# A change to a kernel

A Trainium2 kernel in raw Bass. Each change is traced through the code before it is run; then its result is given, and at the end why.

## The inputs

The reference program's inputs, by name, type and shape:

~~~text
L0_attn_X: float32 [1, 1024, 256]
L0_attn_Wq: float32 [256, 256]
L0_attn_Wk: float32 [256, 64]
L0_attn_Wv: float32 [256, 64]
L0_attn_Wo: float32 [256, 256]
L0_ffn_gate_weight: float32 [16, 256]
L0_ffn_expert_bias: float32 [16]
L0_ffn_gate_proj: float32 [16, 128, 256]
L0_ffn_up_proj: float32 [16, 128, 256]
L0_ffn_down_proj: float32 [16, 256, 128]
L0_ffn_shared_gate: float32 [128, 256]
L0_ffn_shared_up: float32 [128, 256]
L0_ffn_shared_down: float32 [256, 128]
L0_c: float32 [1, 256]
L0_wmod: float32 [256, 1536]
L1_attn_Wq: bfloat16 [4, 256, 256]
L1_attn_bq: bfloat16 [4, 256]
L1_attn_Wk: bfloat16 [4, 256, 256]
L1_attn_bk: bfloat16 [4, 256]
L1_attn_Wv: bfloat16 [4, 256, 256]
L1_attn_bv: bfloat16 [4, 256]
L1_attn_Wo: bfloat16 [4, 256, 256]
L1_attn_bo: bfloat16 [4, 256]
L1_ffn_gate_w: float32 [64, 256]
L1_ffn_gate_bias: float32 [64]
L1_ffn_w1: float32 [64, 64, 256]
L1_ffn_w2: float32 [64, 256, 64]
L1_ffn_shared_up: float32 [256, 256]
L1_ffn_shared_down: float32 [256, 256]
L1_c: float32 [1, 256]
L1_wmod: float32 [256, 1536]
~~~

## The kernel

This version passes the check below. Parts that the changes do not touch are left out, as marked.

~~~python
import concourse.bass as bass
from concourse import mybir
from concourse.alu_op_type import AluOpType as ALU
from contextlib import ExitStack
import numpy as np
F32 = mybir.dt.float32
F32R = mybir.dt.float32r
BF16 = mybir.dt.bfloat16
ACT = mybir.ActivationFunctionType
AX = mybir.AxisListType
P = 128
T = 1024
# ... lines 13 to 15 left out
HALF = 512
# ... lines 17 to 43 left out
        self.ps = ctx.enter_context(nc.psum_tensor("ps", [P, BANKS, HALF], F32))
# ... lines 45 to 61 left out
class Modulation:
# ... lines 63 to 65 left out
        self.nc, self.chip, self.mod, self.c_cols, self.wmod = nc, chip, chip.mods[layer], c_cols, wmod
# ... lines 67 to 88 left out
    def columns(self, dve, bank):
# ... lines 90 to 98 left out
        order.link(nc.vector.tensor_scalar(minus, gates, -1.0, None, ALU.mult))
        order.mark(nc.vector.tensor_scalar(sign, sign, 2.0, -1.0, ALU.mult, ALU.add))
        order.link(nc.vector.tensor_tensor(size, gates, minus, ALU.max))
        order.link(nc.vector.tensor_scalar(size, size, 0.25, None, ALU.max))
        nc.vector.tensor_tensor(gates, sign, size, ALU.mult).then_inc(self.ready, 1)
# ... lines 104 to 136 left out
def norm(nc, chip, tag, layer, shift, scale, beside, mod=None):
    n = f"ln{tag}_"
    with ExitStack() as ctx:
        xn = chip.sb(n + "xn", [P, NJ, D], ctx=ctx)
        hf = chip.sb(n + "hf", [P, 2, HALF], ctx=ctx)
# ... lines 142 to 181 left out
        def _(dve):
# ... lines 183 to 195 left out
            order.link(nc.vector.tensor_tensor(r1[:], r0[:], r0[:], ALU.mult))
            order.link(nc.vector.tensor_tensor(r1[:], r1[:], var[:], ALU.mult))
            order.link(nc.vector.tensor_scalar(r1[:], r1[:], -0.5, 1.5, ALU.mult, ALU.add))
            order.link(nc.vector.tensor_tensor(rstd[:], r0[:], r1[:], ALU.mult))
            nc.vector.scalar_tensor_tensor(nmr[:], mv[:, :, 0], -1.0, rstd[:], ALU.mult, ALU.mult)\
                .then_inc(rstd_ready, 1)
            for j in (2, 3, 6, 7):
                nc.vector.tensor_scalar(xn[:, j, :], chip.ps[:, j // 2, (j % 2) * D:(j % 2 + 1) * D],
                                        mv[:, j, 0:1], rstd[:, j:j + 1], ALU.subtract, ALU.mult)\
# ... lines 205 to 207 left out
            for i in range(NH * NC):
# ... lines 209 to 211 left out
                order.link(nc.vector.tensor_scalar(hf[:, i % 2, :], chip.ps[:, 4 + i, :],
                                                   mod_col(chip, layer, scale, c), mod_col(chip, layer, shift, c),
                                                   ALU.mult, ALU.add))
                nc.vector.tensor_tensor(chip.h_lo[:, c, cols], hf[:, i % 2, :],
                                        chip.h_hi[:, c, cols].bitcast(F32), ALU.subtract)
# ... lines 217 to 243 left out
class Attention0Weights:
# ... lines 245 to 265 left out
    def split(self, pool, repq_r, id_r, ident):
# ... lines 267 to 274 left out
        for k in range(NC):
            order.mark(nc.gpsimd.tensor_tensor(self.wd[1][:, k], wide[k], self.wd[0][:, k].bitcast(F32),
                                               ALU.subtract))
        order.settle()
        nc.gpsimd.tensor_tensor(self.wv[1][:], v, self.wv[0][:].bitcast(F32), ALU.subtract)\
# ... lines 280 to 289 left out
        self.nc, self.chip, self.wo = nc, chip, wo
# ... lines 291 to 305 left out
def attention0_project(nc, chip, att):
    with ExitStack() as ctx:
# ... lines 308 to 323 left out
        def _(dve):
            for n, (t, half) in enumerate(JOBS):
                dve.wait_ge(hi_done, n + 1)
                nc.vector.scalar_tensor_tensor(qT[:, t, half * HALF:(half + 1) * HALF],
                                               hi[:, n % 2, :].bitcast(F32), lane[:, 0:1], chip.ps[:, n % 2, :],
                                               ALU.mult, ALU.add).then_inc(freed, 1)
# ... lines 330 to 338 left out
        def _(act):
            for n, (t, half) in enumerate(JOBS):
# ... lines 341 to 343 left out
                nc.scalar.activation(hi[:, n % 2, :], chip.ps[:, n % 2, :], ACT.Copy).then_inc(hi_done, 1)
# ... lines 345 to 372 left out
def attention0_core(nc, chip, att):
    ps = chip.ps
# ... lines 375 to 379 left out
    SLOTS = 4
    SCALE = float(DH) ** -0.5
    LASTG = KV_HEADS - 1
    with ExitStack() as ctx:
# ... lines 384 to 406 left out
        def is_first(g):
            return isinstance(g, int) and g == 0
        def is_last(g):
            return isinstance(g, int) and g == LASTG
# ... lines 411 to 423 left out
        def _(pe):
# ... lines 425 to 481 left out
            def body(g, par, pair1, pair2):
# ... lines 483 to 492 left out
                for step in range(STEPS):
# ... lines 494 to 500 left out
                    for pair in range(2):
# ... lines 502 to 510 left out
                        elif not is_first(g):
# ... lines 512 to 545 left out
        def _(act):
            def keep_q(dst, sem, done, value, half):
                act.wait_ge(sem, value)
                nc.scalar.activation(dst[:, half * HALF:(half + 1) * HALF], ps[:, TRB, :], ACT.Copy)\
# ... lines 550 to 556 left out
            def values_out(g, qh):
# ... lines 558 to 560 left out
                elif not is_first(g):
                    act.wait_ge(o_turned, g * NH - 1)
                nc.scalar.activation(ot[:, qh, :], ps[:, PVB, :], ACT.Copy).then_inc(o_out, 1)
# ... lines 564 to 586 left out
        def _(dve):
# ... lines 588 to 593 left out
            def negate(base, qh, m4_used):
# ... lines 595 to 600 left out
                nc.vector.tensor_tensor(m4q[:, js, :, M_LO], nm[:, js], m4q[:, js, :, M_HI].bitcast(F32),
                                        ALU.subtract).then_inc(m_ready, 1)
            def outputs(g, qh):
# ... lines 604 to 607 left out
                nc.vector.tensor_tensor(cols.rearrange("p q (h d) -> p q h d", h=GQ), turned[:, :, :, 0:DH],
                                        rinv[:].unsqueeze(3).to_broadcast([P, 4, GQ, DH]), ALU.mult)\
# ... lines 610 to 660 left out
def attention0_output(nc, chip, att):
    with ExitStack() as ctx:
# ... lines 663 to 669 left out
        def _(dve):
# ... lines 671 to 673 left out
            nc.vector.tensor_tensor(w_lo[:], w_raw[:], w_hi[:].bitcast(F32), ALU.subtract).then_inc(w_split, 1)
            for i in range(NH * NC):
# ... lines 676 to 678 left out
                nc.vector.tensor_tensor(chip.h_lo[:, c, cols], chip.ps[:, i, :], chip.h_hi[:, c, cols].bitcast(F32),
                                        ALU.subtract).then_inc(lo_done, 1)
            for i in range(NH * NC):
# ... lines 682 to 684 left out
                nc.vector.scalar_tensor_tensor(chip.xT[:, c, cols], chip.ps[:, 4 + i, :], mod_col(chip, 0, 2, c),
                                               chip.xT[:, c, cols], ALU.mult, ALU.add)
        @block.scalar
        def _(act):
            for i in range(NH * NC):
                half, c = i // NC, i % NC
                act.wait_ge(turned, i + 1)
                nc.scalar.activation(chip.h_hi[:, c, half * HALF:(half + 1) * HALF], chip.ps[:, i, :], ACT.Copy)\
# ... lines 693 to 710 left out
class Router:
# ... lines 712 to 714 left out
        self.nc, self.chip, self.sources, E, G = nc, chip, (gate_w, gate_b, tri), n_experts, n_groups
# ... lines 716 to 732 left out
    def load(self, sp):
        gate_w, gate_b, tri = self.sources
        E, G = self.E, self.G
# ... lines 736 to 738 left out
    def split(self, pool):
# ... lines 740 to 742 left out
        self.nc.gpsimd.tensor_tensor(self.lo[:], self.raw[:], self.hi[:].bitcast(F32), ALU.subtract)\
            .then_inc(self.w_split, 1)
    def logits(self, pe):
        chip, E = self.chip, self.E
# ... lines 747 to 764 left out
    def choose(self, dve, between):
# ... lines 766 to 790 left out
        other = gsum[:].unsqueeze(2).to_broadcast([P, NJ, G, G])
        own = gsum[:].unsqueeze(3).to_broadcast([P, NJ, G, G])
        order.mark(tt(cmp_a[:], other, own, ALU.is_gt))
        order.link(tt(cmp_b[:], other, own, ALU.is_ge))
        order.link(tt(cmp_b[:], cmp_b[:], tri_t[:].unsqueeze(1).to_broadcast([P, NJ, G, G]), ALU.mult))
# ... lines 796 to 800 left out
        order.link(ts(gfill[:], gmask[:], BIG, -BIG, ALU.mult, ALU.add))
        m4 = masked[:].rearrange("p j (g e) -> p (j g) e", g=G)
        wide = [P, JG, ES]
        order.link(tt(m4, b, gmask[:].rearrange("p j g -> p (j g)").unsqueeze(2).to_broadcast(wide), ALU.mult))
# ... lines 805 to 816 left out
        order.link(tt(masked[:], masked[:], score[:], ALU.mult))
# ... lines 818 to 820 left out
        order.link(ts(winv[:], winv[:], scaling, None, ALU.mult))
        between()
        order.link(tt(masked[:], masked[:], winv[:].unsqueeze(2).to_broadcast([P, NJ, E]), ALU.mult))
        order.link(nc.vector.tensor_copy(cw[:, :, 0:E], masked[:]))
        order.link(tt(cw[:, :, 64:64 + E], masked[:], cw[:, :, 0:E].bitcast(F32), ALU.subtract))
        nc.vector.tensor_copy(winv[:], wsum[:]).then_inc(self.cw_ready, 1)
    def keep(self, dve):
        for half in range(NH):
            dve.wait_ge(self.turned, half + 1)
            self.nc.vector.tensor_copy(self.cwT[:, half * HALF:(half + 1) * HALF],
                                       self.chip.ps[:, self.TURN_BANK + half, :]).then_inc(self.ready, 1)
class Experts:
    loaded = False
    SLOTS = 3
    def __init__(self, nc, chip, ctx, tag, source, gated, n_plain, e2):
        self.nc, self.source, self.gated, self.n_plain, self.e2 = nc, source, gated, n_plain, e2
        self.n_units = source.shape[0]
        self.ups = 2 if gated else 1
        self.wup = self.ups * NC * P
        wall = self.wup + D
        n = f"e{tag}_"
        self.raw = [chip.sb(f"{n}raw{i}", [P, wall], ctx=ctx) for i in range(self.SLOTS)]
        self.w_hi = [chip.sb(f"{n}wh{i}", [P, wall], F32R, ctx) for i in range(self.SLOTS)]
        self.w_lo = [chip.sb(f"{n}wl{i}", [P, wall], F32R, ctx) for i in range(self.SLOTS)]
        self.pick = [chip.sb(f"{n}pk{i}", [P, P], F32R, ctx) for i in range(self.SLOTS)]
        self.e2_t = chip.sb(n + "e2", [P, 64], ctx=ctx)
        self.zero = chip.sb(n + "zero", [P, 1], ctx=ctx)
        self.w_in = [chip.sem(f"{n}win{i}") for i in range(self.SLOTS)]
        self.e2_in, self.w_split, self.down_mm, self.order_sem = (chip.sem(n + s) for s in ("e2", "ws", "dm", "po"))
        self.loops = (self.n_units - self.SLOTS) // self.SLOTS
    def first_units(self, body):
        for e in range(self.SLOTS):
            body(e, e, 0, e < self.n_plain)
    def later_units(self, eng, body):
        with eng.Fori(0, self.loops) as i:
            for u in range(self.SLOTS):
                body(i * self.SLOTS + (self.SLOTS + u), u, i + 1, False)
        for e in range(self.SLOTS * (self.loops + 1), self.n_units):
            body(e, e % self.SLOTS, e // self.SLOTS, False)
    def units(self, eng, body):
        self.first_units(body)
        self.later_units(eng, body)
    def load_unit(self, sp, e, slot, before):
        if not (isinstance(before, int) and before == 0):
            sp.wait_ge(self.w_split, e - (self.SLOTS - 1))
        sp.dma_start(self.raw[slot][:], self.source[e]).then_inc(self.w_in[slot], 16)
    def split_unit(self, pool, order, e, slot, before, plain):
        nc, n_plain = self.nc, self.n_plain
        raw, w_hi, w_lo, pick = self.raw[slot], self.w_hi[slot], self.w_lo[slot], self.pick[slot]
        order.done = e + 1 if plain else e * 2 + (1 - n_plain) if n_plain <= 1 else e * 2 - (n_plain - 1)
        if not (isinstance(before, int) and before == 0):
            pool.wait_ge(self.down_mm, e * 2 - (2 * self.SLOTS - 2))
        pool.wait_ge(self.w_in[slot], before * 16 + 16)
        def keep(dst, src, zeros):
            order.link(nc.gpsimd.tensor_tensor(dst, src, zeros, ALU.add))
        keep(w_hi[:], raw[:], self.zero[:].to_broadcast(list(raw.shape)))
        if self.gated and not plain:
            keep(pick[:], self.e2_t[:, bass.ds(e - n_plain, 1)].to_broadcast([P, P]), self.zero[:].to_broadcast([P, P]))
        elif not plain:
            keep(pick[:].rearrange("p (a b) -> p a b", a=2),
                 self.e2_t[:, bass.ds(e * 2 - 2 * n_plain, 2)].unsqueeze(2).to_broadcast([P, 2, 64]),
                 self.zero[:].unsqueeze(2).to_broadcast([P, 2, 64]))
        nc.gpsimd.tensor_tensor(w_lo[:], raw[:], w_hi[:].bitcast(F32), ALU.subtract).then_inc(self.w_split, 1)
        pool.wait_ge(self.w_split, e + 1)
    def load(self, sp):
        sp.dma_start(self.e2_t[:], self.e2).then_inc(self.e2_in, 16)
        self.first_units(lambda e, slot, before, plain: self.load_unit(sp, e, slot, before))
    def split(self, pool):
        order = Order(pool, self.order_sem)
        order.link(self.nc.gpsimd.memset(self.zero[:], 0.0))
        pool.wait_ge(self.e2_in, 16)
        self.first_units(lambda e, slot, before, plain: self.split_unit(pool, order, e, slot, before, plain))
def experts(nc, chip, tag, exp, layer, router, mod=None):
    NP, cwT = exp.n_plain, router.cwT
    gated, n_units, UPS, WUP, WSLOTS, units = exp.gated, exp.n_units, exp.ups, exp.wup, exp.SLOTS, exp.units
    w_hi, w_lo, pick, w_split, down_mm = exp.w_hi, exp.w_lo, exp.pick, exp.w_split, exp.down_mm
    n = f"e{tag}_"
    with ExitStack() as ctx:
        a = chip.sb(n + "a", [P, 2, HALF], ctx=ctx)
        t = chip.sb(n + "t", [P, 2, HALF], ctx=ctx)
        hf = chip.sb(n + "hf", [P, 2, HALF], ctx=ctx)
        hh = chip.sb(n + "hh", [P, 2, HALF], F32R, ctx)
        hl = chip.sb(n + "hl", [P, 2, HALF], F32R, ctx)
        first_mm, up_mm, pick_mm, a_done, t_done, hf_done, hh_done, hl_done = (
            chip.sem(n + s) for s in ("fm", "um", "bm", "a", "t", "hf", "hh", "hl"))
        block = ctx.enter_context(nc.Block())
        def first(e):
            return isinstance(e, int) and e == 0
        @block.sync
        def _(sp):
# ... lines 911 to 916 stand in the diff
        def up_bank(half):
            return 5 if gated else 4 + half
        def pick_bank(half):
            return 6 if gated else 6 + half
        @block.tensor
        def _(pe):
            def up(e, par, half, plain):
                cols = slice(half * HALF, (half + 1) * HALF)
                u = e * 2 + half
                now = not first(e)
                for m in range(UPS):
                    bank = 4 if gated and m == 0 else up_bank(half)
                    if gated:
                        if now or half:
                            pe.wait_ge(a_done if m == 0 else t_done, u)
                    elif now:
                        pe.wait_ge(a_done, u - 1)
                    three_parts(chip.ps[:, bank, :], nc,
                                lambda k: w_hi[par][:, (m * NC + k) * P:(m * NC + k + 1) * P],
                                lambda k: w_lo[par][:, (m * NC + k) * P:(m * NC + k + 1) * P],
                                lambda k: chip.h_hi[:, k, cols], lambda k: chip.h_lo[:, k, cols],
                                range(NC)).then_inc(first_mm if m == 0 else up_mm, 1)
                if isinstance(e, int) and e == NP and half == 0:
                    if mod:
                        mod.products(pe, router.TURN_BANK)
                        pe.wait_ge(mod.ready, 1)
                    router.turn(pe)
# ... lines 944 to 950 stand in the diff
                pe.wait_ge(hl_done, e * 2 + (half + 1))
                for c in range(NC):
                    for r, (w, h) in enumerate(((w_hi, hh), (w_hi, hl), (w_lo, hh))):
                        mm = nc.tensor.matmul(chip.ps[:, c * NH + half, :],
                                              w[par][:, WUP + c * P:WUP + (c + 1) * P], h[:, half, :],
                                              start=(first(e) and r == 0), stop=(last and r == 2),
                                              skip_group_check=True)
                mm.then_inc(down_mm, 1)
            def body(e, par, before, plain):
                pe.wait_ge(w_split, e + 1)
                for half in range(2):
                    up(e, par, half, plain)
                    if not first(e):
                        down(e - 1, (par - 1) % WSLOTS, half, False)
            router.logits(pe)
            units(pe, body)
            for half in range(2):
                down(n_units - 1, (n_units - 1) % WSLOTS, half, True)
        @block.scalar
        def _(act):
            def body(e, par, before, plain):
                for half in range(2):
                    u = e * 2 + half
                    bank = 4 if gated else 4 + half
                    act.wait_ge(first_mm, u + 1)
                    if not first(e):
# ... lines 977 to 982 stand in the diff
                    nc.scalar.activation(hh[:, half, :], hf[:, half, :], ACT.Copy).then_inc(hh_done, 1)
            if mod:
                mod.activate(act)
            chip.warm_up(ACT.Sigmoid)
            router.scores(act)
            if gated:
                chip.warm_up(ACT.Silu)
# ... lines 990 to 1047 stand in the diff
                dve.wait_ge(down_mm, 2 * n_units - 1 + half)
                for c in range(NC):
                    cols = slice(half * HALF, (half + 1) * HALF)
                    nc.vector.scalar_tensor_tensor(chip.xT[:, c, cols], chip.ps[:, c * NH + half, :],
                                                   mod_col(chip, layer, 5, c), chip.xT[:, c, cols], ALU.mult, ALU.add)
class Attention1Weights:
    loaded = False
    SCALE = float(D) ** -0.5
    def __init__(self, nc, chip, ctx, matrices, biases):
        self.nc, self.matrices, self.biases = nc, matrices, biases
        self.raw = chip.sb("b_wraw", [P, 4, NC, D], BF16, ctx)
        self.b_raw = chip.sb("b_braw", [P, 4, LAYERS, NC], BF16, ctx)
        self.w = chip.sb("b_w", [P, 4, NC, D], F32R, ctx)
        self.w_in, self.wo_in, self.b_in, self.w_ready, self.order_sem = (
            chip.sem("b_" + s) for s in ("win", "woin", "bin", "wok", "sord"))
    def load_qkv(self, sp, i):
        for n in range(3):
            sp.dma_start(self.raw[:, n], self.matrices[n][i].rearrange("(k p) n -> p k n", p=P))\
                .then_inc(self.w_in, 16)
    def load_o(self, sp, i):
        sp.dma_start(self.raw[:, 3], self.matrices[3][i].rearrange("(k p) n -> p k n", p=P)).then_inc(self.wo_in, 16)
    def load(self, sp):
        self.load_qkv(sp, 0)
        for n, m in enumerate(self.biases):
            sp.dma_start(self.b_raw[:, n], m.rearrange("l p c -> p l c")).then_inc(self.b_in, 16)
        self.load_o(sp, 0)
    def split(self, pool):
        pool.wait_ge(self.w_in, 48)
        for m in (1, 0, 2):
            if m == 0:
                op = self.nc.gpsimd.tensor_scalar(self.w[:, m], self.raw[:, m], self.SCALE, None, ALU.mult)
            else:
                op = self.nc.gpsimd.tensor_copy(self.w[:, m], self.raw[:, m])
            op.then_inc(self.w_ready, 1)
def attention1(nc, chip, weights):
    ps = chip.ps
    SCALE = weights.SCALE
    LAST = LAYERS - 1
    PJ, VB, OB = 8, NJ // 2, NC * NH
    T_BANK, O_BANK = 4, 6
    FIRST, SECOND = 0, 2
    SLOTS = 3
    with ExitStack() as ctx:
        w_raw, b_raw, w = weights.raw, weights.b_raw, weights.w
        b_all = chip.sb("b_ball", [P, 4, LAYERS, NC], ctx=ctx)
        b = chip.sb("b_b", [P, 4, NC], ctx=ctx)
        gb = chip.sb("b_gb", [P, NC], ctx=ctx)
        qk_hi = chip.sb("b_qkh", [P, 2, NC, T], F32R, ctx)
        qk_lo = chip.sb("b_qkl", [P, 2, NC, T], F32R, ctx)
        v_hi = chip.sb("b_vh", [P, NJ, D], F32R, ctx)
        v_lo = chip.sb("b_vl", [P, NJ, D], F32R, ctx)
        nm = chip.sb("b_nm", [P, SLOTS], ctx=ctx)
        rs = chip.sb("b_rs", [P, SLOTS], ctx=ctx)
        ri = chip.sb("b_ri", [P, SLOTS], ctx=ctx)
        pr = chip.sb("b_p", [P, SLOTS, T], ctx=ctx)
        pt_hi = chip.sb("b_pth", [P, NJ, T], F32R, ctx)
        pt_lo = chip.sb("b_ptl", [P, NJ, T], F32R, ctx)
        a_hi = chip.sb("b_ah", [P, NC, T], F32R, ctx)
        a_lo = chip.sb("b_al", [P, NC, T], F32R, ctx)
        w_in, wo_in, b_in, w_ready = weights.w_in, weights.wo_in, weights.b_in, weights.w_ready
        names = ("wook", "bok", "pj", "pjh", "pjl", "vm", "vh", "vl", "sm", "mx", "ex",
                 "nr", "tm", "th", "tl", "om", "oh", "ol", "fm", "fh", "fl", "ord")
        (wo_ready, b_ready, pj_mm, pj_hi, pj_lo, v_mm, v_his, v_los, s_mm, s_max, s_exp,
         s_norm, t_mm, t_hi, t_lo, o_mm, o_hi, o_lo, f_mm, f_hi, f_lo, osem) = (
            chip.sem("b_" + s) for s in names)
        block = ctx.enter_context(nc.Block())
        def halfcols(half):
            return slice(half * HALF, (half + 1) * HALF)
        def score_banks(j):
            bank = FIRST if j % 2 else SECOND
            return slice(bank, bank + 2)
        K_FIRST = [(0, 1, 0, 0, FIRST), (1, 1, 1, 0, FIRST + 1)]
        Q_FIRST = [(2, 0, 0, 0, FIRST), (3, 0, 1, 0, FIRST + 1)]
        K_SECOND = [(4, 1, 0, 1, O_BANK), (5, 1, 1, 1, O_BANK + 1)]
        Q_SECOND = [(6, 0, 0, 1, FIRST), (7, 0, 1, 1, FIRST + 1)]
        @block.sync
        def _(sp):
            with sp.Fori(0, LAST) as i:
                sp.wait_ge(w_ready, i * 3 + 3)
                weights.load_qkv(sp, i + 1)
                sp.wait_ge(wo_ready, i + 1)
                weights.load_o(sp, i + 1)
        @block.tensor
        def _(pe):
# ... lines 1132 to 1150 left out
            def layer(i, last_layer):
                def scores(j):
                    if j == 0:
                        pe.wait_ge(pj_lo, i * PJ + 6)
                    elif j == 1:
# ... lines 1156 to 1231 left out
        def _(act):
            def take_weights(m, scale, sem):
                nc.scalar.activation(w[:, m], w_raw[:, m], ACT.Copy, scale=scale).then_inc(sem, 1)
# ... lines 1235 to 1239 left out
            def keep_v(half, i):
                for bank in range(2):
                    act.wait_ge(v_mm, i * VB + (half * 2 + bank + 1))
                    j = half * 4 + bank * 2
                    nc.scalar.activation(v_hi[:, j:j + 2, :], ps[:, T_BANK + bank, :].rearrange("p (j d) -> p j d", j=2),
                                         ACT.Copy).then_inc(v_his, 1)
            def layer(i, last_layer):
# ... lines 1247 to 1253 left out
                def keep_turned(j):
                    act.wait_ge(t_mm, i * NJ + (j + 1))
                    nc.scalar.activation(pt_hi[:, :, j * P:(j + 1) * P],
                                         ps[:, T_BANK:T_BANK + 2, :].rearrange("p b (k q) -> p (b k) q", q=P),
                                         ACT.Copy).then_inc(t_hi, 1)
# ... lines 1259 to 1307 left out
        def _(dve):
            order = Order(dve, osem)
            MARKS = NJ
            def low(dst, psum, bias, hi, sem):
                nc.vector.scalar_tensor_tensor(dst, psum, bias, hi.bitcast(F32), ALU.add, ALU.subtract)\
                    .then_inc(sem, 1)
            def keep(blocks, i):
                for n, m, c, half, bank in blocks:
                    dve.wait_ge(pj_hi, i * PJ + (n + 1))
                    low(qk_lo[:, m, c, halfcols(half)], ps[:, bank, :], b[:, m, c:c + 1],
                        qk_hi[:, m, c, halfcols(half)], pj_lo)
            def keep_v(half, i):
                for bank in range(2):
                    dve.wait_ge(v_his, i * VB + (half * 2 + bank + 1))
                    j = half * 4 + bank * 2
                    nc.vector.tensor_tensor(v_lo[:, j:j + 2, :], ps[:, T_BANK + bank, :].rearrange("p (j d) -> p j d", j=2),
                                            v_hi[:, j:j + 2, :].bitcast(F32), ALU.subtract).then_inc(v_los, 1)
# ... lines 1325 to 1327 left out
            def layer(i, last_layer):
# ... lines 1329 to 1334 left out
                def normalise(j):
# ... lines 1336 to 1338 left out
                    nc.vector.tensor_scalar(pr[:, u, :], pr[:, u, :], ri[:, u:u + 1], None, ALU.mult)\
                        .then_inc(s_norm, 1)
                def low_turned(j):
                    dve.wait_ge(t_hi, i * NJ + (j + 1))
                    cols = slice(j * P, (j + 1) * P)
                    nc.vector.tensor_tensor(pt_lo[:, :, cols],
                                            ps[:, T_BANK:T_BANK + 2, :].rearrange("p b (k q) -> p (b k) q", q=P),
                                            pt_hi[:, :, cols].bitcast(F32), ALU.subtract).then_inc(t_lo, 1)
                def low_values(half, c):
                    dve.wait_ge(o_hi, i * OB + (half * NC + c + 1))
                    low(a_lo[:, c, halfcols(half)], ps[:, O_BANK + c, :], b[:, 2, c:c + 1],
                        a_hi[:, c, halfcols(half)], o_lo)
                def low_h(half):
                    for c in range(NC):
                        dve.wait_ge(f_hi, i * OB + (half * NC + c + 1))
                        low(chip.h_lo[:, c, halfcols(half)], ps[:, SECOND + c, :], b[:, 3, c:c + 1],
                            chip.h_hi[:, c, halfcols(half)], f_lo)
                def residual(half):
                    for c in range(NC):
                        dve.wait_ge(f_mm, i * OB + (half * NC + c + 1))
                        nc.vector.scalar_tensor_tensor(chip.xT[:, c, halfcols(half)], ps[:, SECOND + c, :],
                                                       mod_col(chip, 1, 2, c), chip.xT[:, c, halfcols(half)],
                                                       ALU.mult, ALU.add).then_inc(f_lo, 1)
# ... lines 1362 to 1376 left out
                if last_layer:
                    order.link(nc.vector.tensor_tensor(gb[:], b[:, 3, :], chip.mods[1][:, 2 * NC:3 * NC], ALU.mult))
# ... lines 1379 to 1402 left out
            order.mark(nc.vector.tensor_scalar(b_all[:, 0], b_raw[:, 0], SCALE, None, ALU.mult))
# ... lines 1404 to 1442 left out
        chip = Chip(nc, ctx)
# ... lines 1444 to 1487 left out
def gated_weights(gate, up, down, s_gate, s_up, s_down):
    def first(a, s):
        a = np.concatenate([s[None], a])
        return a.transpose(0, 2, 1).reshape(len(a), NC, P, P).transpose(0, 2, 1, 3).reshape(len(a), P, NC * P)
    last = np.concatenate([s_down[None], down]).transpose(0, 2, 1)
    return np.ascontiguousarray(np.concatenate([first(gate, s_gate), first(up, s_up), last], axis=2))
# ... lines 1494 to 1526 left out
~~~

## The check

Each version is built for the chip and then run in the instruction-level simulator with its race detector on. The run must end, and the outputs must be finite and agree with the reference within bounds. A version can fail by a data race, a semaphore race, a deadlock, NaN or inf, wrong values, a read of memory that it has not written, or a refusal by the build. The simulator fills memory that was never written with NaN and refuses most reads of bytes that still belong to an earlier tile.

## Change 1, to the kernel above

~~~diff
--- before.py
+++ after.py
@@ -911,6 +911,12 @@
             exp.later_units(sp, lambda e, slot, before, plain: exp.load_unit(sp, e, slot, before))
         @block.gpsimd
         def _(pool):
+            for u in range(2 * NP):
+                pool.wait_ge(hh_done, u + 1)
+                if u >= 2:
+                    pool.wait_ge(down_mm, u - 1)
+                nc.gpsimd.tensor_tensor(hl[:, u % 2, :], hf[:, u % 2, :], hh[:, u % 2, :].bitcast(F32), ALU.subtract)\
+                    .then_inc(hl_done, 1)
             order = Order(pool, exp.order_sem)
             exp.later_units(pool, lambda e, slot, before, plain:
                             exp.split_unit(pool, order, e, slot, before, plain))
@@ -944,7 +950,10 @@
                 if not plain:
                     if isinstance(e, int) and e == NP:
                         pe.wait_ge(router.ready, NH)
-                    pe.wait_ge(hf_done if gated else t_done, u if gated else u - 1)
+                    if gated:
+                        pe.wait_ge(hf_done, u)
+                    elif not (isinstance(e, int) and e == NP):
+                        pe.wait_ge(t_done, u - (1 + 2 * NP))
                     nc.tensor.matmul(chip.ps[:, pick_bank(half), :], pick[par][:], cwT[:, cols],
                                      start=True, stop=True).then_inc(pick_mm, 1)
             def down(e, par, half, last):
@@ -977,6 +986,12 @@
                         act.wait_ge(t_done if gated else hf_done, u - 1)
                     nc.scalar.activation(a[:, half, :], chip.ps[:, bank, :], ACT.Silu if gated else ACT.Relu)\
                         .then_inc(a_done, 1)
+                    if plain:
+                        act.wait_ge(t_done if gated else a_done, u + 1)
+                        if not first(e):
+                            act.wait_ge(hl_done, u - 1)
+                        nc.scalar.activation(hf[:, half, :], (t if gated else a)[:, half, :],
+                                             ACT.Copy if gated else ACT.Square).then_inc(hf_done, 1)
                     act.wait_ge(hf_done, u + 1)
                     if not first(e):
                         act.wait_ge(down_mm, u - 1)
@@ -990,58 +1005,45 @@
             units(act, body)
         @block.vector
         def _(dve):
-            def inner(e, half, plain):
+            def times_up(u, half):
+                dve.wait_ge(a_done, u + 1)
+                dve.wait_ge(up_mm, u + 1)
+                nc.vector.tensor_tensor(t[:, half, :], a[:, half, :], chip.ps[:, 5, :], ALU.mult).then_inc(t_done, 1)
+            def inner(e, half):
                 u = e * 2 + half
-                dve.wait_ge(a_done, u + 1)
-                if not first(e):
-                    dve.wait_ge(hl_done, u - 1)
+                dve.wait_ge(hl_done, u - 1)
                 if gated:
-                    dve.wait_ge(up_mm, u + 1)
-                    nc.vector.tensor_tensor(t[:, half, :], a[:, half, :], chip.ps[:, 5, :], ALU.mult)\
+                    times_up(u, half)
+                    dve.wait_ge(t_done, u + 1)
+                    other, picked = t, chip.ps[:, 6, :]
+                    dve.wait_ge(pick_mm, u - (2 * NP - 1))
+                else:
+                    dve.wait_ge(a_done, u + 1)
+                    dve.wait_ge(pick_mm, u - (2 * NP - 1))
+                    nc.vector.tensor_tensor(t[:, half, :], a[:, half, :], chip.ps[:, 6 + half, :], ALU.mult)\
                         .then_inc(t_done, 1)
-                    other = chip.ps[:, 6, :]
-                else:
-                    if not plain:
-                        dve.wait_ge(pick_mm, u - (2 * NP - 1))
-                    nc.vector.tensor_tensor(t[:, half, :], a[:, half, :],
-                                            a[:, half, :] if plain else chip.ps[:, 6 + half, :], ALU.mult)\
-                        .then_inc(t_done, 1)
-                    other = a[:, half, :]
-                dve.wait_ge(t_done, u + 1)
-                if plain:
-                    nc.vector.tensor_copy(hf[:, half, :], t[:, half, :]).then_inc(hf_done, 1)
-                else:
-                    if gated:
-                        dve.wait_ge(pick_mm, u - (2 * NP - 1))
-                    nc.vector.tensor_tensor(hf[:, half, :], t[:, half, :], other, ALU.mult).then_inc(hf_done, 1)
+                    dve.wait_ge(t_done, u - (2 * NP - 1))
+                    other, picked = t, a[:, half, :]
+                nc.vector.tensor_tensor(hf[:, half, :], other[:, half, :], picked, ALU.mult).then_inc(hf_done, 1)
             def low(e, half):
                 u = e * 2 + half
                 dve.wait_ge(hh_done, u + 1)
-                if not first(e):
-                    dve.wait_ge(down_mm, u - 1)
+                dve.wait_ge(down_mm, u - 1)
                 nc.vector.tensor_tensor(hl[:, half, :], hf[:, half, :], hh[:, half, :].bitcast(F32), ALU.subtract)\
                     .then_inc(hl_done, 1)
             def body(e, par, before, plain):
                 if not plain:
                     for half in range(2):
-                        inner(e, half, False)
+                        inner(e, half)
                         low(e, half)
-            steps = []
-            for u in range(2 * NP):
-                steps.append((inner, u // 2, u % 2, True))
-                if u >= 1:
-                    steps.append((low, (u - 1) // 2, (u - 1) % 2))
-            steps.append((low, NP - 1, 1))
-            at = iter(steps)
+            halves = iter(range(2 * NP if gated else 0))
             def between():
-                for step in at:
-                    step[0](*step[1:])
+                for u in halves:
+                    times_up(u, u)
                     break
             router.choose(dve, between)
             if mod:
                 mod.columns(dve, router.TURN_BANK)
-            for step in at:
-                step[0](*step[1:])
             router.keep(dve)
             units(dve, body)
             for half in range(NH):
~~~

### Trace

1. The hunks in order.
 - Hunk 1 (Pool): a loop over u < 2·NP that writes `hl[:, u % 2]` from `hf` and `hh` and increments `hl_done`. It stands before `later_units`.
 - Hunk 2 (PE): the pick wait. Gated is unchanged. Non-gated uses `t_done >= u - (1 + 2*NP)` and has no such wait at e == NP.
 - Hunk 3 (ACT): for plain halves ACT now writes `hf` (Copy of `t`, or Square of `a`) and increments `hf_done`.
 - Hunk 4 (DVE): `times_up` is new. `inner` and `low` serve only non-plain units. The plain steps and the tail loop are removed. `halves` counts 2·NP if gated, else 0.

2. NP for the gated case. `gated_weights` puts a single shared unit in front, and `times_up(u, u)` uses u as a half, so the printed lines fit NP = 1. The non-gated NP is not printed and is kept symbolic.

3. Does the new `t_done` count fit in the non-gated case? Only `inner` increments it, so after half u it holds u − 2NP + 1.
 - `dve.wait_ge(t_done, u - (2 * NP - 1))` asks for exactly that.
 - PE, before overwriting pick bank 6+half, needs half u−2 done, which is u − 1 − 2NP, as written.
 - At e == NP no earlier pick used the bank, and `pe.wait_ge(router.ready, NH)` stands in front, so router reads of the turn banks are over.
 
 The counts agree.

4. Gated plain halves, NP = 1.
 - u=0: ACT writes a[0] (`a_done` 1). DVE `times_up(0,0)` waits `a_done>=1` and `up_mm>=1` and sets `t_done` 1. ACT waits `t_done>=1`, copies to hf[0] (`hf_done` 1), then writes hh[0] (`hh_done` 1). Pool waits `hh_done>=1` and writes hl[0] (`hl_done` 1).
 - u=1: PE waits `a_done>=1` and `t_done>=1` before reusing banks 4 and 5, and the same path follows into half 1.
 
 The path closes provided `between()` is called at least twice in `choose`. One call is printed and the surrounding lines are left out, so a missing second `times_up` cannot be decided. Without `mod`, the removed tail loop would have absorbed a shortage.

5. Does putting the Pool loop before `later_units` block weights needed earlier? Units 0 to 2 are split before this block by `first_units`. The plain units lie within those, since `later_units` passes plain = False. Pool needs `hh_done` up to 2NP and `down_mm` up to 2NP−2, all produced from units already split. No cycle is seen there.

6. Operands. Pool's `tensor_tensor` reads hf and hh and writes hl, all in SBUF, so the rule that GpSimd cannot touch PSUM is not met. ACT Copy and Square read SBUF. `a` is waited on through `a_done>=u+1` and `t` through `t_done>=u+1`. Legal.

7. `hf_done` now has two incrementers, ACT for u < 2NP and DVE afterwards. Can DVE's increment for u=2NP precede ACT's for 2NP−1? DVE waits `a_done >= 2NP+1`. ACT issues that activation after its own `act.wait_ge(hf_done, u + 1)` with u = 2NP−1, which is `hf_done >= 2NP`. The two are therefore ordered through a completed wait, and `hf_done` is sound.

8. WAR on hf and t.
 - ACT's plain writes for u ≥ 2 wait `hl_done >= u-1`, which covers Pool's read of half u−2, since Pool increments alone up to there.
 - DVE overwriting t[0] at u=2NP follows `a_done >= 2NP+1`, which follows ACT's Copy as in step 7.

9. `hl_done` also has two incrementers: Pool for u < 2NP and DVE `low` afterwards. Is Pool's increment for u = 2NP−1 ordered before DVE's for u = 2NP? Take NP = 1, so Pool u=1 and DVE u=2.
 - Pool u=1 waits only `hh_done >= 2`, then reads hf[1] and hh[1] and writes hl[1].
 - DVE `inner(1, 0)` waits `hl_done >= u-1 = 1`, which Pool u=0 alone meets, then `a_done >= 3`, `t_done >= 3`, `pick_mm >= 1`.
 - DVE `low(1, 0)` waits `hh_done >= 3` and `down_mm >= 1`. `down_mm` 1 is down(0, half 0), which needs `hl_done >= 1`.
 - ACT's hh at u=2 waits `hf_done >= 3` and `down_mm >= 1`. ACT's `hl_done` wait is inside `if plain:`.
 
 None of these asks for `hl_done` 2.

10. Could another chain bring in Pool's second increment? `w_split >= 2` and `w_split >= 3`, for units 1 and 2, come from the earlier split, before this Pool loop. `router.ready` is incremented by DVE. PE's `up(1, 0)` waits `a_done`, `t_done` and then `mod.ready`, whose printed increment is on DVE. The Pool work for unit 3 does follow the loop, but PE meets it only at body(3). No printed line orders the two.

11. Consequence. PE's down(0, half 1) executes `pe.wait_ge(hl_done, e * 2 + (half + 1))`, that is 2. It can be met by Pool u=0 plus Pool u=1, or by Pool u=0 plus DVE u=2. In the second case PE reads hl[1] while Pool may still be writing it. Likewise DVE `inner(1, 1)`, u=3, waits `hl_done >= 2`, which DVE's own `low(1, 0)` can supply, and then overwrites hf[1], which Pool u=1 reads. Engines run unsynchronised except through semaphores, as the Trainium skill's architecture page states, so Pool being early in practice is timing, not order.

12. The same with larger NP in the non-gated case, say NP = 2. Pool u=3 waits `hh_done>=4` and `down_mm>=2`. DVE u=4 waits `hl_done>=3`, `hh_done>=5`, `down_mm>=3`, and `down_mm` 3 needs only `hl_done>=3`. The gap is the same at the hand-over from Pool to DVE.

13. Remaining non-plain halves. From u=2NP+2 on, `inner` waits `hl_done >= 2NP+1`. Only Pool's 2NP plus DVE's first two can raise the count that far, so with DVE's two in, Pool's last could still be missing by count, though PE's down would have had to pass as in step 11. No further fault appears in `down_mm` or in the pick counts.

14. Weighing. The hand-over of `hl_done` from Pool to DVE lacks a wait for Pool's last plain half, so the wait for 2NP can be met by different increments. That is met first, at the semaphore itself. The overlaps on hl[1] and hf[1] follow from it. A deadlock from too few `between()` calls is only possible and rests on unseen lines. A pass remains possible if the detector judges only the observed timing, where Pool is far ahead. The forecast is a semaphore race on `hl_done`.

Verdict before the run: it fails with a semaphore race (chance of passing: 20 in 100).

### Result

The version failed with a semaphore race.

~~~text
SemaphoreRace: DVE (I-5663) increments semaphore 187:e0_hl from 2 to 3 and is not ordered after PE (I-5070)'s wait for it >= 2, which can be met by Pool (I-4811) (incremented it to 2) and also by this update: on hardware the wait may pass after either.
~~~

## Trying a fix

Steps 9 to 11 found it: on `e0_hl`, DVE's update from 2 to 3 is `low(1, 0)`, PE's wait for 2 is `down(0, half 1)`, and Pool's update to 2 is u=1. DVE must wait for `2 * NP` before its first increment.

~~~diff
--- before.py
+++ after.py
@@ -1046,4 +1046,5 @@
                 mod.columns(dve, router.TURN_BANK)
             router.keep(dve)
+            dve.wait_ge(hl_done, 2 * NP)
             units(dve, body)
             for half in range(NH):
~~~

Until DVE passes the new wait only Pool increments `hl_done`, so every DVE increment follows all those that PE's wait counted; the overlaps on `hl[1]` and `hf[1]` close too. Pool's last plain half needs `hh_done >= 2 * NP` and `down_mm >= 2 * NP - 2`, neither of which needs a DVE step behind the wait. The remaining risk is a shortage of `between()` calls in the gated case, in lines left out. Chance of passing: 82 in 100.

The patched version passed the check.

The run confirms that the wait for `2 * NP` removes the race and that no deadlock arises from it or from the number of `between()` calls; the patched version was not run on a chip. The patch cures the fault and keeps every part of the change. It gives up the overlap of Pool's last plain half with DVE's `inner(NP, 0)`. By the printed lines the wait could instead stand in `low(NP, 0)`, before its increment; that placement was not run. The "must" above is stricter than the rule: an increment ordered after PE's wait for 2 would be safe as well.

## Why change 1 failed

An increment that a wait did not count is safe when it is ordered after that wait, or after the increments that the wait counted. The message applies this rule to the semaphore. Before the change DVE made all the plain and later increments of `hl_done` in its own program order, so the count alone told PE which halves were written.

A chip could be harmed: the Trainium skill's architecture page orders engines only by semaphores, so PE could read `hl[:, 1]` before Pool finishes it.

The trace in hindsight. Step 9 decided it, with step 11 naming the very wait. Both hold.

The second fault of step 11, DVE overwriting `hf[:, 1]` while Pool reads it, was not reported by a run. The patched version lacks it, since DVE waits for all 2·NP Pool increments first. Step 7 needed no repair: `hf_done` also changes hands, but there DVE's wait on `a_done` already follows ACT's last plain increment.

Steps 4 and 5 touched left-out lines: the number of `between()` calls and the place where `split` is called. The passing run, whose patch is one DVE wait, shows that neither causes a deadlock. Step 2's NP = 1 was inferred; the message's values fit it.

To carry over. When the increments of one semaphore pass from one engine to another part-way, check that the new engine's first increment is ordered after the old one's last, by a wait of its own or through a chain as for `hf_done`, or else after each wait that counts on the old one's increments. A wait for a count two halves back does not give that order by itself.
